# A change to a kernel

A Trainium2 kernel in raw Bass. Each change is traced through the code before it is run; then its result is given, and at the end why.

## The inputs

From the reference program:

~~~python
kernel_name = 'mk_decoder_preln_d1_seqx_r2_2b562a'
~~~

The reference program's inputs, by name, type and shape:

~~~text
x: float32 [2, 2048, 512]
ctx_1024: float32 [2, 128, 512]
mask_SxS2_bk0: bool [2048, 128]
L0_attn_w_fc: float32 [512, 512]
L0_attn_w_proj: float32 [512, 512]
L0_attn_ln_g: float32 [512]
L0_attn_ln_b: float32 [512]
L0_xattn_Wq: float32 [512, 1024]
L0_xattn_Wk: float32 [512, 1024]
L0_xattn_Wv: float32 [512, 1024]
L0_xattn_Wo: float32 [1024, 512]
L0_ffn_gate_w: float32 [512, 32]
L0_ffn_shared_gate_w: float32 [512, 1024]
L0_ffn_shared_up_w: float32 [512, 1024]
L0_ffn_shared_down_w: float32 [1024, 512]
L0_ffn_routed_gate_w: float32 [32, 512, 1024]
L0_ffn_routed_up_w: float32 [32, 512, 1024]
L0_ffn_routed_down_w: float32 [32, 1024, 512]
~~~

## The kernel

This version passes the check below. Parts that the changes do not touch are left out, as marked.

~~~python
from contextlib import ExitStack
import concourse.bass as bass
from concourse import mybir
TOK, C, P = 4096, 512, 128
NB = 2
KC = C // P
TILES = TOK // P
GT = 4
GTOK = GT * P
GROUPS = TOK // GTOK
EPS = 1e-5
class Link:
    def __init__(self, eng, sem, base=0):
        self.eng, self.sem, self.base, self.n = eng, sem, base, 0
    def __call__(self, ins):
        self.n += 1
        ins.then_inc(self.sem, 1)
        self.eng.wait_ge(self.sem, self.base + self.n)
# ... lines 19 to 29 left out
def self_attention(nc, ident, stats, x, w_fc, w_proj, ln_g, ln_b, x1, mybir, bass, ExitStack):
# ... lines 31 to 33 left out
    S = C * C // P
    SC = S // P
    NPAIR = SC // 2
    POOL_LOW = (1, 4, 6)
    NPL = len(POOL_LOW)
    x_t = x.rearrange("(t p) c -> p t c", p=P)
    x1_t = x1.rearrange("(t p) c -> p t c", p=P)
    with ExitStack() as ctx:
        sb = lambda n, s, d=F32: ctx.enter_context(nc.sbuf_tensor("a_" + n, s, d))
        ps = lambda n, s: ctx.enter_context(nc.psum_tensor("a_" + n, s, F32))
        sem = lambda n: ctx.enter_context(nc.semaphore("a_" + n))
# ... lines 45 to 61 left out
        names = ("ident0 ident w_in gb_in stat_in0 stat_in1 stat own_dve own_pool kv_t kvH kvL x_in0 x_in1 prep affined based"
                 " xt qH qL score relu pH p lowD lowP pv oT ot o1 out0 out1").split()
        s = {n: sem(n) for n in names}
        def pools(k, c):
            return NPL * k + sum(1 for m in POOL_LOW if m <= c)
        def dves(k, c):
            return (NPAIR - NPL) * k + sum(1 for m in range(c + 1) if m not in POOL_LOW)
        def wait_low(eng, k, c):
            if c < 0:
                k, c = k - 1, c + NPAIR
            if c in POOL_LOW:
                eng.wait_ge(s["lowP"], pools(k, c))
            else:
                eng.wait_ge(s["lowD"], dves(k, c))
        def groups(eng, body):
            body(0, True, False)
            with eng.Fori(1, GROUPS - 1) as g:
                body(g, False, False)
            body(GROUPS - 1, False, True)
        block = ctx.enter_context(nc.Block())
# ... lines 82 to 122 left out
        def _(pool):
            nc.gpsimd.memset(ident[:, :], 0.0).then_inc(s["ident0"], 1)
            pool.wait_ge(s["ident0"], 1)
            nc.gpsimd.affine_select(out=ident[:, :], in_=ident[:, :], compare_op=ALU.not_equal, fill=1.0,
                                    base=0, pattern=[[-1, P]], channel_multiplier=1).then_inc(s["ident"], 1)
# ... lines 128 to 135 left out
            def low(k, c):
                pool.wait_ge(s["pH"], NPAIR * k + c + 1)
                pool.wait_ge(s["p"], NPAIR * k + c + 1)
                nc.gpsimd.tensor_tensor(pL[:, c % 4, :, :], p[:, c % 2, :, :], pH[:, c % 4, :, :].bitcast(F32),
                                        ALU.subtract).then_inc(s["lowP"], 1)
# ... lines 141 to 143 left out
            def body(g, first, last):
                for h in range(NH):
                    k = g * NH + h
                    low(k, 1)
                    if not last:
                        affine(k + GT, Link(pool, s["own_pool"], k))
                    low(k, 4)
# ... lines 151 to 154 left out
                    low(k, 6)
            groups(pool, body)
        @block.scalar
        def _(act):
            def high(out, in_, func=ACT.Copy):
                return nc.scalar.activation(out, in_, func)
            for n in range(2 * KC):
                act.wait_ge(s["kv_t"], n + 1)
                dst = (kH, vH)[n // KC]
                high(dst[:, (n % KC) * KC:(n % KC + 1) * KC, :], kv[n % 2].rearrange("p (a c) -> p a c", a=KC)).then_inc(s["kvH"], 1)
            def q_high(g, t, h):
                act.wait_ge(s["xt"], t + 1)
                high(qH[:, bass.ds(g % 2, 1), :, h * P:(h + 1) * P].rearrange("p o h c -> p (o h) c"),
# ... lines 168 to 170 left out
            def out_copy(k, h):
                act.wait_ge(s["pv"], NPAIR * (k + 1))
                act.wait_ge(s["ot"], k) if not (isinstance(k, int) and k == 0) else None
                high(oT[:, :], pO[h % 2][:, :]).then_inc(s["oT"], 1)
            def body(g, first, last):
                for h in range(NH):
                    k = g * NH + h
                    for c in range(NPAIR):
# ... lines 179 to 183 left out
                        high(r[:, c % 2, :, :], pS[c % 2][:, :, :], ACT.Relu).then_inc(s["relu"], 1)
# ... lines 185 to 187 left out
                        high(pH[:, c % 4, :, :], r[:, c % 2, :, :], ACT.Square).then_inc(s["pH"], 1)
# ... lines 189 to 195 left out
        def _(dve):
# ... lines 197 to 216 left out
            for n in range(2 * KC):
                dve.wait_ge(s["kvH"], n + 1)
                high, low = ((kH, kL), (vH, vL))[n // KC]
                m = slice((n % KC) * KC, (n % KC + 1) * KC)
                nc.vector.tensor_tensor(low[:, m, :], kv[n % 2].rearrange("p (a c) -> p a c", a=KC),
                                        high[:, m, :].bitcast(F32), ALU.subtract).then_inc(s["kvL"], 1)
# ... lines 223 to 258 left out
            def body(g, first, last):
                for h in range(NH):
                    k = g * NH + h
                    for c in range(NPAIR):
# ... lines 263 to 269 left out
                        if c not in POOL_LOW:
                            dve.wait_ge(s["pH"], n + 1)
                            dve.wait_ge(s["p"], n + 1)
                            nc.vector.tensor_tensor(pL[:, c % 4, :, :], p[:, c % 2, :, :],
                                                    pH[:, c % 4, :, :].bitcast(F32), ALU.subtract).then_inc(s["lowD"], 1)
# ... lines 275 to 290 left out
        def _(pe):
            pe.wait_ge(s["ident"], 1)
            pe.wait_ge(s["w_in"], 32)
            for n in range(2 * KC):
                if n >= 2:
                    pe.wait_ge(s["kvL"], n - 1)
                for cb in range(KC):
                    j = n % KC
                    src = wf[:, cb, j * P:(j + 1) * P] if n < KC else wp[:, j, cb * P:(cb + 1) * P]
                    t = nc.tensor.transpose(kv[n % 2][:, cb * P:(cb + 1) * P], src, ident[:, :])
                t.then_inc(s["kv_t"], 1)
            def x_transpose(t, first):
# ... lines 303 to 305 left out
                for h in range(NH):
                    m = nc.tensor.transpose(pX[:, h, :], qn[:, h * P:(h + 1) * P], ident[:, :])
# ... lines 308 to 320 left out
            def out_transpose(k, first):
# ... lines 322 to 324 left out
                for t in range(GT):
                    m = nc.tensor.transpose(pT[:, t, :], oT[:, t * P:(t + 1) * P], ident[:, :])
                m.then_inc(s["ot"], 1)
            def body(g, first, last):
                pe.wait_ge(s["qL"], GT * g + GT)
                for h in range(NH):
                    k = g * NH + h
                    for c in range(NPAIR):
# ... lines 333 to 336 left out
                        for i in range(2):
                            m = 2 * c + i
                            at = (bass.ds(g % 2, 1), h, slice(None))
                            last_m = split_matmuls(nc, pS[c % 2][:, i, :], (kH[:, m, :], kL[:, m, :]),
                                                   tuple(q[(slice(None), *at)].rearrange("p o c -> p (o c)") for q in (qH, qL)),
# ... lines 342 to 357 left out
def wait(eng, sem, value):
    if not (isinstance(value, int) and value <= 0):
        eng.wait_ge(sem, value)
def split_weights(nc, ctx, tag, parts, mybir):
    F32 = mybir.dt.float32
    SLOTS = 3
    stage = ctx.enter_context(nc.sbuf_tensor(tag + "stage", [128, SLOTS, 1024], F32))
    arrived = [ctx.enter_context(nc.semaphore(f"{tag}w_in{i}")) for i in range(SLOTS)]
    high_done = ctx.enter_context(nc.semaphore(tag + "w_high"))
    low_done = ctx.enter_context(nc.semaphore(tag + "w_low"))
# ... lines 368 to 374 left out
    def high(act, start=0, stop=len(parts)):
        for n in range(start, stop):
            src, hi, _ = parts[n]
            act.wait_ge(arrived[n % SLOTS], 16 * (n // SLOTS + 1))
            nc.scalar.activation(hi, shaped(stage[:, n % SLOTS, :], hi), mybir.ActivationFunctionType.Copy).then_inc(high_done, 1)
    def low(dve, start=0, stop=len(parts)):
        for n in range(start, stop):
            src, hi, lo = parts[n]
            dve.wait_ge(high_done, n + 1)
            nc.vector.tensor_tensor(lo, shaped(stage[:, n % SLOTS, :], lo), hi.bitcast(F32),
                                    mybir.AluOpType.subtract).then_inc(low_done, 1)
    return load, high, low, low_done
# ... lines 387 to 394 left out
def cross_attention(nc, ident, stats, x1, ctx_in, mask, Wq, Wk, Wv, Wo, x2, mybir, bass, ExitStack):
# ... lines 396 to 409 left out
    with ExitStack() as keep:
        sbk = lambda n, s, d=F32: keep.enter_context(nc.sbuf_tensor("b_" + n, s, d))
# ... lines 412 to 416 left out
        with ExitStack() as ctx:
            sb = lambda n, s, d=F32: ctx.enter_context(nc.sbuf_tensor("b_" + n, s, d))
            ps = lambda n, s: ctx.enter_context(nc.psum_tensor("b_" + n, s, F32))
# ... lines 420 to 427 left out
            s = {n: ctx.enter_context(nc.semaphore("bs_" + n)) for n in
                 "c_in zero ct cH cL k_ps kH kL k_out0 k_out1 v_ps vH vL".split()}
# ... lines 430 to 435 left out
            load, high, low, low_done = split_weights(nc, ctx, "bs_", parts, mybir)
            block = ctx.enter_context(nc.Block())
# ... lines 438 to 454 left out
            def _(act):
                copy = lambda out, in_: nc.scalar.activation(out, in_, ACT.Copy)
                for i in range(2):
                    act.wait_ge(s["ct"], i + 1)
                    copy(cH[:, 2 * i:2 * i + 2, :, :], pC[i][:, :, :, :]).then_inc(s["cH"], 1)
                high(act, 0, KC)
                act.wait_ge(s["zero"], 2)
                for j in range(NPAIR):
                    high(act, KC + j // 2, KC + (j + 1) // 2)
                    act.wait_ge(s["k_ps"], j + 1)
                    for i in range(2):
                        row = slice(i * HD, (i + 1) * HD)
                        copy(kH[row, j, i, :], pK[j % 2][row, 0, :])
                    wait(act, s[f"k_out{j % 2}"], 32 * (j // 2))
                    copy(k1[0][:, j % 2, :], pK[j % 2][:, 1, :]).then_inc(s["kH"], 1)
                act.wait_ge(s["zero"], 4)
                for n in range(2 * NB):
                    high(act, 2 * KC + 2 * n, 2 * KC + 2 * n + 2)
                    act.wait_ge(s["v_ps"], n + 1)
                    b, half = divmod(n, 2)
                    for i in range(2):
                        m = copy(vH[:, b, half * NPAIR // 2:(half + 1) * NPAIR // 2, i, i * HD:(i + 1) * HD], pV[n % 2][:, :, i, :])
                    m.then_inc(s["vH"], 1)
            @block.vector
            def _(dve):
                sub = lambda out, in_, hi: nc.vector.tensor_tensor(out, in_, hi.bitcast(F32), ALU.subtract)
                for i in range(2):
                    dve.wait_ge(s["cH"], i + 1)
                    sub(cL[:, 2 * i:2 * i + 2, :, :], pC[i][:, :, :, :], cH[:, 2 * i:2 * i + 2, :, :]).then_inc(s["cL"], 1)
                low(dve, 0, KC)
                for j in range(NPAIR):
                    low(dve, KC + j // 2, KC + (j + 1) // 2)
                    dve.wait_ge(s["kH"], j + 1)
                    for i in range(2):
                        row = slice(i * HD, (i + 1) * HD)
                        sub(kL[row, j, i, :], pK[j % 2][row, 0, :], kH[row, j, i, :])
                    wait(dve, s[f"k_out{j % 2}"], 32 * (j // 2))
                    sub(k1[1][:, j % 2, :], pK[j % 2][:, 1, :], k1[0][:, j % 2, :]).then_inc(s["kL"], 1)
                dve.wait_ge(s["zero"], 4)
                for n in range(2 * NB):
                    low(dve, 2 * KC + 2 * n, 2 * KC + 2 * n + 2)
                    dve.wait_ge(s["vH"], n + 1)
                    b, half = divmod(n, 2)
                    for i in range(2):
                        at = (slice(None), b, slice(half * NPAIR // 2, (half + 1) * NPAIR // 2), i, slice(i * HD, (i + 1) * HD))
                        m = sub(vL[at], pV[n % 2][:, :, i, :], vH[at])
                    m.then_inc(s["vL"], 1)
            @block.tensor
            def _(pe):
                pe.wait_ge(s["c_in"], 16)
                for a in range(KC):
                    for b in range(NB):
                        m = nc.tensor.transpose(pC[a // 2][:, a % 2, b, :], cx[:, b, a * P:(a + 1) * P], ident[:, :])
# ... lines 508 to 526 left out
        with ExitStack() as ctx:
            sb = lambda n, s, d=F32: ctx.enter_context(nc.sbuf_tensor("b_" + n, s, d))
            ps = lambda n, s: ctx.enter_context(nc.psum_tensor("b_" + n, s, F32))
# ... lines 530 to 536 left out
            S = sb("S", [P, 2, SUB, KEYS])
# ... lines 538 to 544 left out
            s = {n: ctx.enter_context(nc.semaphore("b_" + n)) for n in
                 ("m_in own k_in x_in0 x_in1 r_in0 r_in1 bias normed xt xH xL q_ps qH qL score masked nmax exp rinv prob"
                  " tp tH tL pv aH aL wo res seen out0 out1").split()}
            def groups(eng, body):
                for b in range(NB):
                    body(b * BG, b, max(b - 1, 0), b == 0, False)
                    end = (b + 1) * BG - (b == NB - 1)
                    with eng.Fori(b * BG + 1, end) as g:
                        body(g, b, b, False, False)
                body(GROUPS - 1, NB - 1, NB - 1, False, True)
            block = ctx.enter_context(nc.Block())
# ... lines 556 to 655 left out
            def _(dve):
                sub = lambda out, in_, hi: nc.vector.tensor_tensor(out, in_, hi.bitcast(F32), ALU.subtract)
# ... lines 658 to 664 left out
                def x_low(t, i):
                    dve.wait_ge(s["xH"], t + 1)
                    at = (slice(None), slice(None), slice(i * P, (i + 1) * P))
                    sub(xL[at], pX[i % 2], xH[at]).then_inc(s["xL"], 1)
# ... lines 669 to 688 left out
                def t_low(m):
                    dve.wait_ge(s["tH"], m + 1)
                    sub(tL[:, :, :], pT[:, :, :], tH[:, :, :]).then_inc(s["tL"], 1)
                def a_low(m, j):
                    dve.wait_ge(s["aH"], m + 1)
                    sub(aL[:, j, :], pO[:, :], aH[:, j, :]).then_inc(s["aL"], 1)
# ... lines 695 to 713 left out
                for i in range(GT):
                    x_low(i, i)
# ... lines 716 to 718 left out
                def body(g, b, pb, first, last):
                    for j in range(NPAIR):
# ... lines 721 to 727 left out
                        if not last:
                            for i in {NPAIR - 2: (0, 1), NPAIR - 1: (2, 3)}.get(j, ()):
                                x_low(GT * g + GT + i, i)
# ... lines 731 to 749 left out
            def _(pe):
                def x_transpose(t, i, g):
# ... lines 752 to 756 left out
                    for a in range(KC):
                        m = nc.tensor.transpose(pX[i % 2][:, a, :], xn[:, i % 2, a * P:(a + 1) * P], ident[:, :])
# ... lines 759 to 772 left out
                def p_transpose(m, j):
                    pe.wait_ge(s["prob"], m + 1)
                    wait(pe, s["tL"], m)
                    for i in range(2):
                        for t in range(GT):
                            last = nc.tensor.transpose(pT[:, i, t * P:(t + 1) * P], S[:, j % 2, 2 * t + i, :], ident[:, :])
# ... lines 779 to 832 left out
def shared_experts(nc, ident, stats, x2, gate_w, Wg, Wu, Wd, onehot, xs, base_out, mybir, bass, ExitStack):
    F32, F32R = mybir.dt.float32, mybir.dt.float32r
    ALU, ACT, AX = mybir.AluOpType, mybir.ActivationFunctionType, mybir.AxisListType
    EXP = gate_w.shape[1]
    IC = Wg.shape[1] // P
    x2_t, xs_t, out_t = (a.rearrange("(t p) c -> p t c", p=P) for a in (x2, xs, base_out))
    with ExitStack() as ctx:
        sb = lambda n, s, d=F32: ctx.enter_context(nc.sbuf_tensor("c_" + n, s, d))
        ps = lambda n, s: ctx.enter_context(nc.psum_tensor("c_" + n, s, F32))
# ... lines 842 to 849 left out
        sg, h = sb("sg", [P, 2, GTOK]), sb("h", [P, 2, GTOK])
# ... lines 851 to 857 left out
        s = {n: ctx.enter_context(nc.semaphore("c_" + n)) for n in
             ("ramp g_in rH rL x_in0 x_in1 r_in0 r_in1 normed xt xH xL gate up sig gated h hH hL logit top own score xs xs_out"
              " down sum out0 out1").split()}
# ... lines 861 to 869 left out
        def groups(eng, body):
            body(0, True, False)
            with eng.Fori(1, GROUPS - 1) as g:
                body(g, False, False)
            body(GROUPS - 1, False, True)
        block = ctx.enter_context(nc.Block())
        row = lambda a, t: a[:, bass.ds(t, 1), :].rearrange("p o c -> p (o c)")
        @block.sync
        def _(sp):
# ... lines 879 to 888 left out
            def body(g, first, last):
                sp.wait_ge(s["xs"], g + 1)
                sp.dma_start(xs_t[:, bass.ds(g * GT, GT), :], xo[:, :, :]).then_inc(s["xs_out"], 16)
                for i in range(GT):
# ... lines 893 to 896 left out
                    wait(sp, s["sum"], t - 1)
# ... lines 898 to 901 left out
            def store(t, i):
                sp.wait_ge(s["sum"], t + 1)
# ... lines 904 to 912 left out
        def _(act):
# ... lines 914 to 922 left out
            def body(g, first, last):
                for i in range(IC):
# ... lines 925 to 927 left out
                    nc.scalar.activation(sg[:, i % 2, :], pG[i % 2][:, :], ACT.Sigmoid).then_inc(s["sig"], 1)
# ... lines 929 to 942 left out
        def _(dve):
            sub = lambda out, in_, hi: nc.vector.tensor_tensor(out, in_, hi.bitcast(F32), ALU.subtract)
# ... lines 945 to 950 left out
            def x_low(t, i):
                dve.wait_ge(s["xH"], t + 1)
                at = (slice(None), slice(None), slice(i * P, (i + 1) * P))
                sub(xL[at], pX[:, :, :], xH[at]).then_inc(s["xL"], 1)
# ... lines 955 to 983 left out
            for i in range(GT):
                x_low(i, i)
# ... lines 986 to 988 left out
            def body(g, first, last):
                for i in range(IC):
                    n = IC * g + i
                    dve.wait_ge(s["sig"], n + 1)
                    nc.vector.tensor_tensor(sg[:, i % 2, :], sg[:, i % 2, :], pG[i % 2][:, :], ALU.mult).then_inc(s["gated"], 1)
# ... lines 994 to 996 left out
                    nc.vector.tensor_tensor(h[:, i % 2, :], sg[:, i % 2, :], pU[i % 2][:, :], ALU.mult).then_inc(s["h"], 1)
# ... lines 998 to 1002 left out
                    sub(hL[:, i, :], h[:, i % 2, :], hH[:, i, :]).then_inc(s["hL"], 1)
# ... lines 1004 to 1008 left out
                for i in range(GT):
                    if not last:
                        x_low(GT * g + GT + i, i)
# ... lines 1012 to 1017 left out
                    nc.vector.tensor_tensor(o3[:, i % 2, :], pD[i % 2][:, :], xr[:, i % 2, :], ALU.add).then_inc(s["sum"], 1)
            groups(dve, body)
        @block.tensor
        def _(pe):
            def x_transpose(t, i):
                pe.wait_ge(s["normed"], t + 1)
                wait(pe, s["xL"], t)
                for a in range(KC):
                    m = nc.tensor.transpose(pX[:, a, :], x3[:, i, a * P:(a + 1) * P], ident[:, :])
                m.then_inc(s["xt"], 1)
            for i in range(GT):
                x_transpose(i, i)
            def hidden(out, wH, wL, i, count):
                for a in range(KC):
                    at = (slice(None), a, slice(i * P, (i + 1) * P))
                    m = split_matmuls(nc, out, (wH[at], wL[at]), (xH[:, a, :], xL[:, a, :]), a == 0, a == KC - 1)
                m.then_inc(count, 1)
            def logits(g):
                pe.wait_ge(s["own"], SL + RL * g)
                for t in range(GT):
                    for a in range(KC):
                        at = (slice(None), a, slice(t * P, (t + 1) * P))
                        m = split_matmuls(nc, pR[:, t, :], (xH[at], xL[at]), (rH[:, a, :], rL[:, a, :]), a == 0, a == KC - 1)
                m.then_inc(s["logit"], 1)
            def body(g, first, last):
                pe.wait_ge(s["xL"], GT * g + GT)
                if first:
                    pe.wait_ge(s["rL"], 1)
                    pe.wait_ge(low_done, KC)
                for i in range(IC):
                    n = IC * g + i
                    wait(pe, s["h"], n - 1)
                    hidden(pG[i % 2][:, :], wgH, wgL, i, s["gate"])
                    if first and i == 0:
                        pe.wait_ge(low_done, 2 * KC)
                    hidden(pU[i % 2][:, :], wuH, wuL, i, s["up"])
                    if i == 0:
                        logits(g)
                for i in range(GT):
                    t = GT * g + i
                    if not last:
                        x_transpose(t + GT, i)
                    if first and i == 0:
                        pe.wait_ge(low_done, len(parts))
                    wait(pe, s["sum"], t - 1)
                    for c in range(IC):
                        if i == 0:
                            pe.wait_ge(s["hL"], IC * g + c + 1)
                        at = (slice(None), c, slice(i * P, (i + 1) * P))
                        m = split_matmuls(nc, pD[i % 2][:, :], (hH[at], hL[at]), (wdH[:, c, :], wdL[:, c, :]), c == 0, c == IC - 1)
                    m.then_inc(s["down"], 1)
            groups(pe, body)
def routing_tables(nc, onehot, index, table, weights, mybir, ExitStack):
    F32, BF, I32 = mybir.dt.float32, mybir.dt.bfloat16, mybir.dt.int32
    ALU, AX = mybir.AluOpType, mybir.AxisListType
    EXP = onehot.shape[2]
    NSLOT, NIDX = table.shape[2], index.shape[1]
    with ExitStack() as ctx:
        sb = lambda n, s, d=F32: ctx.enter_context(nc.sbuf_tensor("r_" + n, s, d))
        ps = lambda n, s: ctx.enter_context(nc.psum_tensor("r_" + n, s, F32))
        tri, ones = sb("tri", [P, P], BF), sb("ones", [P, P], BF)
        rampi, lanei = sb("rampi", [P, P], I32), sb("lanei", [P, 1], I32)
        ramp, lane, thr = sb("ramp", [P, P]), sb("lane", [P, 1]), sb("thr", [P, EXP - 1])
        A, B = sb("A", [P, TILES, EXP]), sb("B", [P, TILES, EXP])
        cmp_n, cmp_s = sb("cmp_n", [P, EXP, EXP - 1]), sb("cmp_s", [P, NSLOT + 1, EXP])
        n_e, ea, eb, st128 = sb("n_e", [P, EXP]), sb("ea", [P, EXP]), sb("eb", [P, EXP]), sb("st128", [P, EXP])
        pos, posr, posq = sb("pos", [P, TILES]), sb("posr", [P, TILES]), sb("posq", [P, TILES])
        pi, pt = sb("pi", [P, TILES], I32), sb("pt", [P, TILES], I32)
        inrow, inslot = sb("inrow", [P, TILES, P], BF), sb("inslot", [P, TILES, 3, NIDX], BF)
        e_of, act_f, idx_f = sb("e_of", [P, NSLOT + 1]), sb("act_f", [P, NSLOT]), sb("idx_f", [P, NIDX])
        pR, pT = ps("pR", [P, 2, TILES // 2, EXP]), ps("pT", [P, 2, TILES // 2, EXP])
        pI = ps("pI", [P, 3, NIDX])
        s = {n: ctx.enter_context(nc.semaphore("r_" + n)) for n in "ones tri rampi own counted placed indexed".split()}
        block = ctx.enter_context(nc.Block())
        @block.sync
        def _(sp):
            for n in range(weights.pieces):
                weights.load(sp, 0, n)
        @block.scalar
        def _(act):
            for n in range(weights.pieces):
                weights.high(act, nc.scalar.copy, 0, n)
        @block.gpsimd
        def _(pool):
            nc.gpsimd.memset(ones[:, :], 1.0).then_inc(s["ones"], 1)
            nc.gpsimd.iota(rampi[:, :], pattern=[[1, P]], base=0, channel_multiplier=0).then_inc(s["rampi"], 1)
            nc.gpsimd.iota(lanei[:, :], pattern=[[0, 1]], base=0, channel_multiplier=1).then_inc(s["rampi"], 1)
# ... lines 1105 to 1112 stand in the diff
            half = TILES // 2
            for i in range(2):
                nc.tensor.matmul(pR[:, i, :, :], tri[:, :], onehot[:, i * half:(i + 1) * half, :], start=True, stop=True)
            for i in range(2):
                m = nc.tensor.matmul(pT[:, i, :, :], ones[:, :], onehot[:, i * half:(i + 1) * half, :], start=True, stop=True)
            m.then_inc(s["counted"], 1)
            pe.wait_ge(s["placed"], 1)
            for t in range(TILES):
                m = nc.tensor.matmul(pI[:, :, :], inrow[:, t, :], inslot[:, t, :, :], start=t == 0, stop=t == TILES - 1)
            m.then_inc(s["indexed"], 1)
        @block.vector
        def _(dve):
            v = nc.vector
            link = Link(dve, s["own"])
            flat = lambda a: a.rearrange("p i t e -> p (i t) e")
            dve.wait_ge(s["rampi"], 2)
            link(v.tensor_copy(ramp[:, :], rampi[:, :]))
            link(v.tensor_copy(lane[:, :], lanei[:, :]))
            link(v.tensor_scalar(thr[:, :], ramp[:, 1:EXP], float(P), None, ALU.mult))
            dve.wait_ge(s["counted"], 1)
            link(v.tensor_copy(A[:, :, :], flat(pT[:, :, :, :])))
            def running(a, b, n, axis_len):
                d = 1
                while d < axis_len:
                    v.tensor_copy(b[:, 0:d], a[:, 0:d])
                    link(v.tensor_tensor(b[:, d:], a[:, d:], a[:, 0:axis_len - d], ALU.add))
                    a, b, d = b, a, 2 * d
                return a
            incl = running(A, B, TILES, TILES)
            link(v.tensor_tensor(cmp_n[:, :, :], incl[:, TILES - 1, :].unsqueeze(2).to_broadcast([P, EXP, EXP - 1]),
                                 thr[:, :].unsqueeze(1).to_broadcast([P, EXP, EXP - 1]), ALU.is_gt))
            link(v.tensor_reduce(n_e[:, :], cmp_n[:, :, :], axis=AX.X, op=ALU.add))
            link(v.tensor_scalar(n_e[:, :], n_e[:, :], 1.0, None, ALU.add))
            link(v.tensor_copy(ea[:, :], n_e[:, :]))
            end = running(ea, eb, EXP, EXP)
            link(v.tensor_tensor(st128[:, :], end[:, :], n_e[:, :], ALU.subtract))
            link(v.tensor_scalar(st128[:, :], st128[:, :], float(P), None, ALU.mult))
            other = B if incl is A else A
            link(v.tensor_tensor(other[:, :, :], incl[:, :, :], flat(pT[:, :, :, :]), ALU.subtract))
            link(v.tensor_tensor(other[:, :, :], other[:, :, :], flat(pR[:, :, :, :]), ALU.add))
            link(v.tensor_tensor(other[:, :, :], other[:, :, :], st128[:, :].unsqueeze(1).to_broadcast([P, TILES, EXP]), ALU.add))
            link(v.tensor_tensor(other[:, :, :], other[:, :, :], onehot[:, :, :], ALU.mult))
            link(v.tensor_reduce(pos[:, :], other[:, :, :], axis=AX.X, op=ALU.add))
            link(v.tensor_copy(pi[:, :], pos[:, :]))
            link(v.tensor_single_scalar(pt[:, :], pi[:, :], P - 1, op=ALU.bitwise_and))
            link(v.tensor_copy(posr[:, :], pt[:, :]))
            link(v.tensor_single_scalar(pi[:, :], pi[:, :], P.bit_length() - 1, op=ALU.logical_shift_right))
            link(v.tensor_copy(posq[:, :], pi[:, :]))
            link(v.tensor_tensor(inrow[:, :, :], posr[:, :].unsqueeze(2).to_broadcast([P, TILES, P]),
                                 ramp[:, :].unsqueeze(1).to_broadcast([P, TILES, P]), ALU.is_equal))
            link(v.tensor_tensor(inslot[:, :, 0, :], posq[:, :].unsqueeze(2).to_broadcast([P, TILES, NIDX]),
                                 ramp[:, 0:NIDX].unsqueeze(1).to_broadcast([P, TILES, NIDX]), ALU.is_equal))
            link(v.tensor_scalar(inslot[:, :, 1, :], inslot[:, :, 0, :], lane[:, 0:1], None, ALU.mult))
            link(v.tensor_tensor(inslot[:, :, 2, :], inslot[:, :, 0, :], ramp[:, 0:TILES].unsqueeze(2).to_broadcast([P, TILES, NIDX]), ALU.mult))
            v.tensor_copy(idx_f[:, :], ramp[:, 0:NIDX]).then_inc(s["placed"], 1)
            link(v.tensor_tensor(cmp_s[:, :, :], ramp[:, 0:NSLOT + 1].unsqueeze(2).to_broadcast([P, NSLOT + 1, EXP]),
                                 end[:, :].unsqueeze(1).to_broadcast([P, NSLOT + 1, EXP]), ALU.is_ge))
            link(v.tensor_reduce(e_of[:, :], cmp_s[:, :, :], axis=AX.X, op=ALU.add))
            link(v.tensor_copy(table[:, 1, :], e_of[0:1, 0:NSLOT]))
            link(v.tensor_copy(table[:, 2, :], end[0:1, EXP - 1:EXP].to_broadcast([1, NSLOT])))
            link(v.tensor_tensor(act_f[:, :], e_of[:, 1:NSLOT + 1], e_of[:, 0:NSLOT], ALU.subtract))
            link(v.scalar_tensor_tensor(out=act_f[:, :], in0=e_of[:, 0:NSLOT], scalar=float(EXP - 1), in1=act_f[:, :],
                                        op0=ALU.is_lt, op1=ALU.mult))
            link(v.scalar_tensor_tensor(out=act_f[:, :], in0=e_of[:, 0:NSLOT], scalar=float(EXP), in1=act_f[:, :],
                                        op0=ALU.is_lt, op1=ALU.add))
            link(v.tensor_copy(table[:, 0, :], act_f[0:1, :]))
            dve.wait_ge(s["indexed"], 1)
            link(v.tensor_scalar(idx_f[:, :], pI[:, 0, :], -float(TOK), float(TOK), ALU.mult, ALU.add))
            link(v.tensor_tensor(idx_f[:, :], idx_f[:, :], pI[:, 1, :], ALU.add))
            link(v.scalar_tensor_tensor(out=idx_f[:, :], in0=pI[:, 2, :], scalar=float(P), in1=idx_f[:, :], op0=ALU.mult, op1=ALU.add))
            link(v.tensor_copy(index[:, :], idx_f[:, :]))
class ExpertWeights:
    def __init__(self, nc, ctx, Wg, Wu, Wd, mybir, bass):
        F32, F32R = mybir.dt.float32, mybir.dt.float32r
        self.nc, self.Wg, self.Wu, self.Wd, self.bass, self.F32, self.sub = nc, Wg, Wu, Wd, bass, F32, mybir.AluOpType.subtract
# ... lines 1188 to 1210 stand in the diff
        one = lambda w: w[self.bass.ds(e, 1), :, :].rearrange("o (a p) n -> (o a) p n", p=P)
        if n < self.gate_up:
            a, columns = n % KC, slice(n // KC * self.half, (n // KC + 1) * self.half)
            for i, w in enumerate((self.Wg, self.Wu)):
                sp.dma_start(self.raw[:, n, i, :], one(w)[a, :, columns]).then_inc(self.arrived[n], 16)
        else:
            a = 2 * (n - self.gate_up)
# ... lines 1218 to 1229 stand in the diff
    EXP, _, IW = weights.Wg.shape
    IC = IW // P
    HALF = weights.half
# ... lines 1233 to 1240 stand in the diff
    with ExitStack() as ctx:
        sb = lambda n, s, d=F32: ctx.enter_context(nc.sbuf_tensor("d_" + n, s, d))
        ps = lambda n, s: ctx.enter_context(nc.psum_tensor("d_" + n, s, F32))
        xg, bg, og = sb("xg", [P, C]), sb("bg", [P, C]), sb("og", [P, C])
        ix, ib, iw = (sb(n, [P, 1], I32) for n in ("ix", "ib", "iw"))
        xH, xL = (sb(n, [P, KC, P], F32R) for n in ("xH", "xL"))
        sg, h = sb("sg", [P, 2, HALF]), sb("h", [P, 2, HALF])
        hH, hL = (sb(n, [P, IC, P], F32R) for n in ("hH", "hL"))
        pG = [ps(f"pG{i}", [P, HALF]) for i in range(2)]
        pU = [ps(f"pU{i}", [P, HALF]) for i in range(2)]
        pT = [ps(f"pT{i}", [P, IC // 2, P]) for i in range(2)]
        pX, pD = ps("pX", [P, KC, P]), ps("pD", [P, C])
        names = ("zero ix ib iw x_in b_in turn xt xH xL silu h ht hH hL used sum").split()
        s = {n: ctx.enter_context(nc.semaphore("d_" + n)) for n in names}
        def slots(eng, body):
            look = lambda i, t, top: eng.value_load(table[0:1, i, bass.ds(t, 1)], min_val=0, max_val=top)
            with eng.Fori(0, table.shape[2] // BLOCK) as b:
                with eng.If(look(0, b * BLOCK, 2) > 0):
                    with eng.Fori(0, BLOCK) as i:
                        t = b * BLOCK + i
                        kind = look(0, t, 2)
                        with eng.If(kind == 1):
                            body(t, look(1, t, EXP), False)
                        with eng.If(kind == 2):
                            body(t, look(1, t, EXP), True)
        def after(t, n):
            return PIECES * t + len(AHEAD) + (0 if n in AHEAD else ORDER.index(n) + 1)
        block = ctx.enter_context(nc.Block())
        @block.sync
        def _(sp):
            with sp.Fori(1, EXP) as e:
                for n in range(PIECES):
                    wait_low(sp, e - 1, n)
                    weights.load(sp, e, n)
        @block.gpsimd
        def _(pool):
            indirect = bass.IndirectOffsetOnAxis
            bound = pool.to_reg(TOK - 1)
            for a in (xg, bg):
                nc.gpsimd.memset(a[:, :], 0.0).then_inc(s["zero"], 1)
            pool.wait_ge(s["zero"], 2)
            def indirect_dma(count, **how):
                pool.indirect_dma_start(bounds_check=bound, oob_is_err=False, **how).then_inc(count, 16)
            def gather_x(t, copied, count, arrived):
                nc.gpsimd.tensor_copy(ix[:, :], index[:, bass.ds(t, 1)]).then_inc(copied, 1)
                pool.wait_ge(s["zero"], 2)
                pool.wait_ge(copied, count)
                indirect_dma(arrived, out=xg[:, :], out_offset=None, in_=xs, in_offset=indirect(ap=ix[:, 0:1], axis=0))
            def gather_base(t):
                nc.gpsimd.tensor_copy(ib[:, :], index[:, bass.ds(t, 1)]).then_inc(s["ib"], 1)
                pool.wait_ge(s["zero"], 2)
                pool.wait_ge(s["ib"], t + 1)
                indirect_dma(s["b_in"], out=bg[:, :], out_offset=None, in_=base, in_offset=indirect(ap=ib[:, 0:1], axis=0))
            nc.gpsimd.memset(iw[:, :], 0).then_inc(s["iw"], 1)
            pool.wait_ge(s["iw"], 1)
            gather_x(0, s["zero"], 3, s["turn"])
            gather_base(0)
            pool.wait_ge(s["turn"], 16)
# ... lines 1299 to 1308 stand in the diff
                pool.wait_ge(s["turn"], 16 * t + 16)
                nc.gpsimd.tensor_copy(iw[:, :], index[:, bass.ds(t, 1)]).then_inc(s["iw"], 1)
                pool.wait_ge(s["zero"], 2)
                pool.wait_ge(s["iw"], t + 2)
                pool.wait_ge(s["sum"], t + 2)
                indirect_dma(s["turn"], out=out, out_offset=indirect(ap=iw[:, 0:1], axis=0), in_=og[:, :], in_offset=None)
                pool.wait_ge(s["b_in"], 16 * t + 16)
                gather_base(t + 1)
            slots(pool, body)
            used = pool.value_load(table[0:1, 2, 0:1], min_val=EXP, max_val=table.shape[2] - 1)
            pool.wait_ge(s["turn"], 16 * used + 16)
            pool.wait_ge(s["b_in"], 16 * used + 16)
            pool.wait_ge(s["x_in"], 16 * used + 16)
        @block.scalar
        def _(act):
            def x_high(t):
# ... lines 1325 to 1330 stand in the diff
                        if split:
                            act.wait_ge(s["used"], after(t, n))
                            weights.high(act, nc.scalar.copy, e + 1, n)
                def silu(n):
                    act.wait_ge(s["used"], after(t, KC * (n + 1) - 1))
                    nc.scalar.activation(sg[:, n, :], pG[n][:, :], ACT.Silu).then_inc(s["silu"], 1)
                def h_high(n):
                    act.wait_ge(s["ht"], 2 * t + n + 1)
# ... lines 1339 to 1352 stand in the diff
            sub = lambda out, in_, hi: nc.vector.tensor_tensor(out, in_, hi.bitcast(F32), ALU.subtract)
# ... lines 1354 to 1367 stand in the diff
                    dve.wait_ge(s["silu"], 2 * t + n + 1)
                    dve.wait_ge(s["h"], 2 * t + 2)
                    nc.vector.tensor_tensor(h[:, n, :], sg[:, n, :], pU[n][:, :], ALU.mult).then_inc(s["h"], 1)
# ... lines 1371 to 1386 stand in the diff
                dve.wait_ge(s["sum"], t + 1)
                nc.vector.tensor_tensor(og[:, :], pD[:, :], bg[:, :], ALU.add).then_inc(s["sum"], 1)
                low(10, 11)
            slots(dve, body)
        @block.tensor
        def _(pe):
            def x_transpose(arrived, count):
                pe.wait_ge(arrived, count)
                for a in range(KC):
                    m = nc.tensor.transpose(pX[:, a, :], xg[:, a * P:(a + 1) * P], ident[:, :])
                m.then_inc(s["xt"], 1)
            x_transpose(s["turn"], 16)
            def gate_up(e, half, chunks):
                for a in chunks:
                    n = half * KC + a
                    wait_low(pe, e, n)
                    for x, w, first, last in ((xH, wH, a == 0, False), (xH, wL, False, False), (xL, wH, False, a == KC - 1)):
                        for j, bank in enumerate((pG, pU)):
                            m = nc.tensor.matmul(bank[half][:, :], x[:, a, :], w[:, n, j, :], start=first, stop=last)
                    m.then_inc(s["used"], 1)
            pe.wait_ge(s["xL"], 1)
            pe.wait_ge(s["h"], 2)
            gate_up(0, 0, AHEAD)
            def body(t, e, split):
                def h_transpose(half):
                    pe.wait_ge(s["h"], 2 * t + 2 + half + 1)
                    for c in range(IC // 2):
                        m = nc.tensor.transpose(pT[half][:, c, :], h[:, half, c * P:(c + 1) * P], ident[:, :])
                    m.then_inc(s["ht"], 1)
                def down(n):
                    wait_low(pe, e, n)
                    pe.wait_ge(s["hL"], 2 * t + (n - GU) // (DN // 2) + 1)
                    for i in range(2):
                        c = 2 * (n - GU) + i
                        m = split_matmuls(nc, pD[:, :], (hH[:, c, :], hL[:, c, :]), (wH[:, n, i, :], wL[:, n, i, :]), c == 0, c == IC - 1)
                    m.then_inc(s["used"], 1)
                gate_up(e, 0, range(KC // 2, KC))
                gate_up(e, 1, range(KC - 1))
                h_transpose(0)
                gate_up(e, 1, (KC - 1,))
                x_transpose(s["x_in"], 16 * t + 16)
                pe.wait_ge(s["sum"], t + 1)
                down(GU)
                down(GU + 1)
                h_transpose(1)
                pe.wait_ge(s["xL"], t + 2)
                gate_up(e + 1 if split else e, 0, AHEAD)
                down(GU + 2)
                down(GU + 3)
            slots(pe, body)
def decoder_layer(nc, x, ctx_in, mask, w_fc, w_proj, ln_g, ln_b, Wq, Wk, Wv, Wo, gate_w, sg_w, su_w, sd_w, rg_w, ru_w, rd_w, out):
    F32 = mybir.dt.float32
    x1, x2, xs, base = (nc.dram_tensor(n, (TOK, C), F32, kind="Internal").ap() for n in ("x1", "x2", "xs", "base"))
    slots = 2 * (TOK // P)
    experts = gate_w.shape[1]
    with ExitStack() as ctx:
        ident = ctx.enter_context(nc.sbuf_tensor("ident", [P, P], F32))
        stats = ctx.enter_context(nc.sbuf_tensor("stats", [P, TILES, KC, 6], F32))
        self_attention(nc, ident, stats, x, w_fc, w_proj, ln_g, ln_b, x1, mybir, bass, ExitStack)
        cross_attention(nc, ident, stats, x1, ctx_in, mask, Wq, Wk, Wv, Wo, x2, mybir, bass, ExitStack)
        onehot = ctx.enter_context(nc.sbuf_tensor("onehot", [P, TILES, experts], mybir.dt.bfloat16))
        index = ctx.enter_context(nc.sbuf_tensor("index", [P, slots + 2], mybir.dt.int32))
        table = ctx.enter_context(nc.sbuf_tensor("table", [1, 3, slots], mybir.dt.int32))
        shared_experts(nc, ident, stats, x2, gate_w, sg_w, su_w, sd_w, onehot, xs, base, mybir, bass, ExitStack)
        weights = ExpertWeights(nc, ctx, rg_w, ru_w, rd_w, mybir, bass)
        routing_tables(nc, onehot, index, table, weights, mybir, ExitStack)
        routed_experts(nc, ident, xs, base, weights, index, table, out, mybir, bass, ExitStack)
_INS = ["x", "ctx_1024", "mask_SxS2_bk0", "L0_attn_w_fc", "L0_attn_w_proj", "L0_attn_ln_g", "L0_attn_ln_b",
        "L0_xattn_Wq", "L0_xattn_Wk", "L0_xattn_Wv", "L0_xattn_Wo", "L0_ffn_gate_w", "L0_ffn_shared_gate_w",
        "L0_ffn_shared_up_w", "L0_ffn_shared_down_w", "L0_ffn_routed_gate_w", "L0_ffn_routed_up_w", "L0_ffn_routed_down_w"]
def kernel(**inputs):
    import numpy as np
    import concourse.bacc as bacc
    from concourse.bass_utils import run_bass_kernel_spmd
    nc = bacc.Bacc("TRN2", target_bir_lowering=False, num_devices=1)
    arrays, args = {}, []
    for name in _INS:
        a = np.ascontiguousarray(inputs[name])
        if name == "x":
            a = a.reshape(TOK, C)
# ... lines 1467 to 1472 left out
~~~

## The check

Each version is built for the chip and then run in the instruction-level simulator with its race detector on. The run must end, and the outputs must be finite and agree with the reference within bounds. A version can fail by a data race, a semaphore race, a deadlock, NaN or inf, wrong values, a read of memory that it has not written, or a refusal by the build. The simulator fills memory that was never written with NaN and refuses most reads of bytes that still belong to an earlier tile. The race detector takes semaphore waits and drains, with what follows from them, as order. Queue order serves between TensorE's matmuls and transposes, except in the row-tile case below; on another engine it does not order a compute instruction's write after an earlier compute instruction's read, whatever the distance. It also counts as data races, when nothing orders them, two engines on one PSUM bank and 32-partition quadrant, reads included; two matmuls from different row tiles of one tiling mode into one bank and quadrant; and two Pool instructions in which different Q7 cores both read or both write the same 16 partitions, the cores being counted from each operand's start partition. A wait on an engine's compute instruction covers its earlier compute instructions. Most reads of SBUF or PSUM bytes last written under another tensor's name are refused, padding included.

## Change 1, to the kernel above

~~~diff
--- before.py
+++ after.py
@@ -1105,8 +1105,6 @@
             pool.wait_ge(s["ones"], 1)
             nc.gpsimd.affine_select(out=tri[:, :], in_=ones[:, :], compare_op=ALU.is_gt, fill=0.0,
                                     base=0, pattern=[[1, P]], channel_multiplier=-1).then_inc(s["tri"], 1)
-            for n in range(weights.pieces):
-                weights.low(pool, nc.gpsimd, 0, n)
         @block.tensor
         def _(pe):
             pe.wait_ge(s["tri"], 1)
@@ -1188,23 +1186,14 @@
         self.half = Wg.shape[2] // 2
         self.gate_up = 2 * KC
         self.pieces = self.gate_up + Wg.shape[2] // P // 2
-        self.pool_low = (3, 7)
-        self.dve_high = ()
         sb = lambda n, d: ctx.enter_context(nc.sbuf_tensor("e_" + n, [P, self.pieces, 2, self.half], d))
         self.raw, self.wH, self.wL = sb("raw", F32), sb("wH", F32R), sb("wL", F32R)
-        self.s = {n: ctx.enter_context(nc.semaphore("e_" + n)) for n in "highA highD lowD lowP".split()}
+        self.s = {n: ctx.enter_context(nc.semaphore("e_" + n)) for n in "high low".split()}
         self.arrived = [ctx.enter_context(nc.semaphore(f"e_w_in{n}")) for n in range(self.pieces)]
-    def _count(self, members, complement, e, n):
-        group = [m for m in range(self.pieces) if (m in members) != complement]
-        return len(group) * e + sum(1 for m in group if m <= n)
-    def high_count(self, n):
-        return self.s["highD" if n in self.dve_high else "highA"]
-    def low_count(self, n):
-        return self.s["lowP" if n in self.pool_low else "lowD"]
     def wait_high(self, eng, e, n):
-        eng.wait_ge(self.high_count(n), self._count(self.dve_high, n not in self.dve_high, e, n))
+        eng.wait_ge(self.s["high"], self.pieces * e + n + 1)
     def wait_low(self, eng, e, n):
-        eng.wait_ge(self.low_count(n), self._count(self.pool_low, n not in self.pool_low, e, n))
+        eng.wait_ge(self.s["low"], self.pieces * e + n + 1)
     def wait_raw(self, eng, e, n):
         eng.wait_ge(self.arrived[n], (32 if n < self.gate_up else 16) * (e + 1))
     def load(self, sp, e, n):
@@ -1218,12 +1207,12 @@
             sp.dma_start(self.raw[:, n, :, :], one(self.Wd)[a:a + 2, :, :].rearrange("a p n -> p a n")).then_inc(self.arrived[n], 16)
     def high(self, eng, copy, e, n):
         self.wait_raw(eng, e, n)
-        copy(self.wH[:, n, :, :], self.raw[:, n, :, :]).then_inc(self.high_count(n), 1)
+        copy(self.wH[:, n, :, :], self.raw[:, n, :, :]).then_inc(self.s["high"], 1)
     def low(self, eng, unit, e, n):
         self.wait_raw(eng, e, n)
         self.wait_high(eng, e, n)
         unit.tensor_tensor(self.wL[:, n, :, :], self.raw[:, n, :, :], self.wH[:, n, :, :].bitcast(self.F32),
-                           self.sub).then_inc(self.low_count(n), 1)
+                           self.sub).then_inc(self.s["low"], 1)
 def routed_experts(nc, ident, xs, base, weights, index, table, out, mybir, bass, ExitStack):
     F32, F32R, I32 = mybir.dt.float32, mybir.dt.float32r, mybir.dt.int32
     ALU, ACT = mybir.AluOpType, mybir.ActivationFunctionType
@@ -1233,8 +1222,6 @@
     BLOCK = 8
     GU, PIECES = weights.gate_up, weights.pieces
     DN = PIECES - GU
-    POOL_LOW = weights.pool_low
-    DVE_LOW = tuple(n for n in range(PIECES) if n not in POOL_LOW)
     AHEAD = (0, 1)
     ORDER = (2, 3, 4, 5, 6, 7, 8, 9, *AHEAD, 10, 11)
     wH, wL, wait_low = weights.wH, weights.wL, weights.wait_low
@@ -1299,10 +1286,6 @@
             pool.wait_ge(s["xt"], 1)
             gather_x(1, s["ix"], 1, s["x_in"])
             def body(t, e, split):
-                if split:
-                    for n in POOL_LOW:
-                        pool.wait_ge(s["used"], after(t, n))
-                        weights.low(pool, nc.gpsimd, e + 1, n)
                 pool.wait_ge(s["x_in"], 16 * t + 16)
                 pool.wait_ge(s["xt"], t + 2)
                 gather_x(t + 2, s["ix"], t + 2, s["x_in"])
@@ -1325,6 +1308,7 @@
                 act.wait_ge(s["xt"], t + 1)
                 nc.scalar.copy(xH[:, :, :], pX[:, :, :]).then_inc(s["xH"], 1)
             x_high(0)
+            nc.scalar.activation(sg[0:1, 0, 0:1], ident[0:1, 0:1], ACT.Silu)
             def body(t, e, split):
                 def high(*pieces):
                     for n in pieces:
@@ -1339,14 +1323,14 @@
                     nc.scalar.copy(hH[:, 4 * n:4 * n + 4, :], pT[n][:, :, :]).then_inc(s["hH"], 1)
                 high(0, 1)
                 silu(0)
-                high(2, 3, 4)
+                high(2)
                 h_high(0)
-                high(5)
+                high(3)
                 silu(1)
                 x_high(t + 1)
-                high(6, 7)
+                high(4, 5)
                 h_high(1)
-                high(8, 9, 10, 11)
+                high(6, 7, 8, 9, 10, 11)
             slots(act, body)
         @block.vector
         def _(dve):
@@ -1354,14 +1338,18 @@
             def x_low(t):
                 dve.wait_ge(s["xH"], t + 1)
                 sub(xL[:, :, :], pX[:, :, :], xH[:, :, :]).then_inc(s["xL"], 1)
-            x_low(0)
             for n in range(2):
                 nc.vector.memset(h[:, n, :], 0.0).then_inc(s["h"], 1)
             nc.vector.memset(og[:, :], 0.0).then_inc(s["sum"], 1)
+            for n in range(KC + 2):
+                weights.low(dve, nc.vector, 0, n)
+            x_low(0)
+            for n in range(KC + 2, PIECES):
+                weights.low(dve, nc.vector, 0, n)
             def body(t, e, split):
                 def low(*pieces):
                     for n in pieces:
-                        if split and n in DVE_LOW:
+                        if split:
                             dve.wait_ge(s["used"], after(t, n))
                             weights.low(dve, nc.vector, e + 1, n)
                 def gate(n):
@@ -1371,16 +1359,16 @@
                 def h_low(n):
                     dve.wait_ge(s["hH"], 2 * t + n + 1)
                     sub(hL[:, 4 * n:4 * n + 4, :], pT[n][:, :, :], hH[:, 4 * n:4 * n + 4, :]).then_inc(s["hL"], 1)
-                low(0)
+                low(0, 1)
                 gate(0)
-                low(1, 2, 4)
+                low(2)
                 h_low(0)
-                low(5)
+                low(3)
                 gate(1)
                 x_low(t + 1)
-                low(6)
+                low(4, 5)
                 h_low(1)
-                low(8, 9)
+                low(6, 7, 8, 9)
                 dve.wait_ge(s["used"], PIECES * (t + 1) + len(AHEAD))
                 dve.wait_ge(s["b_in"], 16 * t + 16)
                 dve.wait_ge(s["turn"], 16 * t + 16)
~~~

### Trace

1. Hunks in order.
   - Routing Pool block: the expert-0 `weights.low(pool, ...)` loop goes.
   - `ExpertWeights`: four counters become `high` and `low`. Wait values become `pieces*e+n+1`.
   - `high` and `low` increment those two semaphores.
   - `POOL_LOW` and `DVE_LOW` go. The Pool body loses its split lows.
   - Act prologue gains `activation(sg[0:1, 0, 0:1], ident[0:1, 0:1], ACT.Silu)`, with no increment.
   - Act body: high order is now 0,1 | 2 | 3 | 4,5 | 6..11.
   - DVE prologue: memsets, lows 0..5, `x_low(0)`, lows 6..11.
   - DVE body: low order is now 0,1 | 2 | 3 | 4,5 | 6..9, then the old `low(10, 11)`.

2. Do the new counts match? `gate_up` = 8, and AHEAD plus ORDER give 12 pieces. `wait_low(e, n)` is 12e+n+1, which is right only if lows complete in ascending n. Expert 0: DVE does 0..5 then 6..11, giving 1..12. A split does 0,1,2,3,4,5,6,7,8,9,10,11, giving 13..24. Highs: the routing block does 0..11 on Act, and a split does 0..11 in order. Each semaphore has one incrementing engine, so no other increment can meet a wait. The counts agree.

3. Is any wait left over from the removed Pool work? PE and SP both go through `wait_low`, now fed by DVE. SP loads expert 1 piece n after `wait_low(sp, 0, n)`, values 1..12, which the DVE prologue supplies. `arrived[0]` reaches 32 for e=0 and only goes on to 64 after low(0,0), which itself needed 32 and `high` >= 1. Raw is overwritten only after both of its readers, because low waits on high. That is ordered.

4. Can the prologue stall? DVE lows 0..5 need raw and highs from the routing block, where Act does all twelve without depending on lows. The memsets come first and raise `h` to 2 and `sum` to 1. `x_low(0)` waits for `xH` 1, which needs `xt` 1 from PE after `turn` 16 from Pool's gather. Pool depends on no low. PE then waits for `xL` 1 and `h` 2, and uses pieces 0 and 1. Pieces 6..11 follow with no further dependence on PE. The prologue proceeds.

5. Split trip at t=0, e=0. Act high(0,1) waits for `used` 2, supplied by the AHEAD uses, and for raw of expert 1.
   - silu(0) waits for `used` 4, after pieces 2 and 3. High(2) waits for 3. h_high(0) waits for `ht` 1.
   - DVE low(0,1) and gate(0) give `h` 3, so PE transposes half 0 after pieces 4..6.
   - DVE low(2) and h_low(0) give `hL` 1. Act high(3) needs 4, and silu(1) needs 8, met by piece 7.
   - PE x_transpose waits for `x_in` 16, then down(8) and down(9) use `hL` 1. `used` reaches 10.
   - DVE low(3), gate(1) and x_low(1) follow, with x_high(1) coming from `xt` 2.
   - High and low 4,5 need `used` 5 and 6. h_high(1) needs `ht` 2, after gate(1) gave `h` 4. h_low(1) gives `hL` 2.
   - PE waits for `xL` 2 and `low` 14, both already issued ahead, then uses pieces 10 and 11, for which `hL` 2 arrives.
   - High 6..11 need at most `used` 14, and DVE low(10,11) come after its wait for 14.
   No cycle appears. A middle split adds 12t to each `used` value with the same dependencies.

6. Non-split and last trips: `high` and `low` skip on every engine, and PE takes `e` rather than `e+1` for AHEAD. The low count stays at 12(e+1), so waits for expert e are already satisfied. SP's `Fori(1, EXP)` supplies one load set per advance of expert. Pool's remaining body contains no use of `split`, and its own counts for x_in, iw and b_in are untouched.

7. Could wH or wL be overwritten under PE? Piece 0 waits for `after(t,0)` = 12t+2, which covers its last use for slot t. Piece 6 waits for 12t+7, index 4 of ORDER. Both engines keep these waits. The DVE operands are SBUF with 128 partitions, as in its former lows, and both inputs start at partition 0.

8. The new activation: is its read good? `ident` was built in the first stage and is [P, P], so the [1, 1] read is initialized and the shapes agree. `sg` is declared in this stage, and the write covers one fp32 of row 0, slot 0. No one reads it before silu.

9. Is its write ordered with the next write of those bytes? `silu(0)` at t=0 writes `sg[:, 0, :]`, which includes that element. It waits for `used` >= 4. Those increments come from PE matmuls, whose predecessors are `xL` 1, `h` 2 and the `low` counts. `xL` follows `xH` 1, which is on `x_high(0)`, issued before the new activation. Expert-0 lows follow highs issued in the earlier block. None covers the new activation, because it carries no increment and the first one after it on Act does not feed `used` 4.

10. Might an intermediate Act instruction close it? On a non-split first slot, high(0,1) is skipped, so silu(0) is the next Act engine instruction. On a split first slot, high(0) increments `high` to 13, but `used` 4 needs only expert-0 lows. `act.wait_ge(arrived...)` concerns DMA from SP, gated on DVE lows of expert 0. Neither path brings back completion of the activation.

11. Does queue order suffice? The check grants queue order to TensorE, and takes waits and drains as order elsewhere. The Trainium skill's PSUM page calls the ScalarE queue FIFO, but its VectorE page measured a ScalarE accumulator output used as the next op's scale read stale without a semaphore, so FIFO is not completion. The code guards the similar pairs: the `h` memset by `dve.wait_ge(s["h"], 2*t + 2)`, the `og` memset by `sum`, and `iw` by `pool.wait_ge(s["iw"], 1)`. This pair has no such line. The value itself would be right under in-order writes.

12. Weighing: the counters, the deadlock walk and the weight reuse all close. What remains is the unguarded write-write pair on `sg[0, 0, 0]`, present on every schedule. The doubt is whether the detector flags two same-engine writes, since its stated rule names only a write after a read. The forecast is a data race between the warm-up Silu and the first `silu(0)`.

Verdict before the run: it fails with a data race (chance of passing: 42 in 100).

### Result

The version failed with a data race.

~~~text
RaceCondition: Single-core race (core 0)
WRITE(d_sg) without proper synchronization with prior op WRITE(d_sg) which is Activation instruction #1565, but this WRITE is only synchronized with Activation instructions through #1564.
Prior Instruction I-12550 : ACT Activation out=[dt.float32@d_sg_set:[[1024, 1], [1, 1]]] in=[dt.float32@ident_set:[[128, 1], [1, 1]], 0, 1, 0] func=ActivationFunctionType.Silu 
Current Instruction I-12670 : ACT Activation wait:S[d_used]>=R[Activation_tmp_12667] out=[dt.float32@d_sg_set:[[1024, 128], [1, 512]]] in=[dt.float32@d_pG0_set:[[512, 128], [1, 512]], 0, 1, 0] func=ActivationFunctionType.Silu  update:S[d_silu]++1
~~~

## Trying a fix

Step 9 found it. Prior write I-12550, Activation #1565, is the warm-up Silu; I-12670, which waits on `d_used`, is `silu(0)`, synchronized only through #1564. The warm-up needs its own increment and a ScalarE wait before the slots; a separate semaphore leaves the counts of `silu` and `zero` intact.

~~~diff
--- before.py
+++ after.py
@@ -1238,5 +1238,5 @@
         pT = [ps(f"pT{i}", [P, IC // 2, P]) for i in range(2)]
         pX, pD = ps("pX", [P, KC, P]), ps("pD", [P, C])
-        names = ("zero ix ib iw x_in b_in turn xt xH xL silu h ht hH hL used sum").split()
+        names = ("zero ix ib iw x_in b_in turn xt xH xL warm silu h ht hH hL used sum").split()
         s = {n: ctx.enter_context(nc.semaphore("d_" + n)) for n in names}
         def slots(eng, body):
@@ -1309,5 +1309,6 @@
                 nc.scalar.copy(xH[:, :, :], pX[:, :, :]).then_inc(s["xH"], 1)
             x_high(0)
-            nc.scalar.activation(sg[0:1, 0, 0:1], ident[0:1, 0:1], ACT.Silu)
+            nc.scalar.activation(sg[0:1, 0, 0:1], ident[0:1, 0:1], ACT.Silu).then_inc(s["warm"], 1)
+            act.wait_ge(s["warm"], 1)
             def body(t, e, split):
                 def high(*pieces):
~~~

The wait on `warm` puts completion of the warm-up before every `silu(0)`, on split and non-split slots alike. It cannot deadlock, since the warm-up waits on nothing that follows it. The change removed two semaphores and this adds one, so the total stays below the starting kernel's. The remaining risk is a second fault in the reordered highs and lows that the first message hid; their counts agree on recount. Chance of passing: 88 in 100.

The patched version passed the check.

The run confirms that an increment on the warm-up and a ScalarE wait close the race, and that no second fault was hidden behind it in the simulator; the patched version was not run on a chip. The patch cures the fault and keeps the whole change. It gives up any overlap of the warm-up with later ScalarE instructions. The same wait just before the first `silu(0)` would also serve.

## Why change 1 failed

The check takes semaphore waits and drains as order and, between compute instructions of one engine, grants queue order only to TensorE's matmuls and transposes, except in the row-tile case. The result shows that this holds for a write after a write on ScalarE too.

Before the change, the first `silu(0)` had no earlier write of `sg` to follow. In later slots its wait on `used` covered the old write through PE's wait on `h` and the wait on `silu` in front of the DVE multiply.

Whether a chip would be harmed is unclear: the Trainium skill's ScalarE and PSUM pages give overlapping back-to-back ACTIVATEs and a strict FIFO queue.

The trace in hindsight. The forecast of a data race was right, by the real cause. Steps 9 and 10 decided it: the activation "carries no increment", and neither a split nor a non-split first slot brings its completion back to `used` 4.

Step 2 has one slip: "AHEAD plus ORDER give 12 pieces". `ORDER` alone has 12 entries because it already contains `*AHEAD`; adding the two gives 14. The piece count 12 and the values 12e+n+1 stand.

The result settles step 12's doubt: the detector does flag two writes by the one ScalarE queue. The pass of the patched version supports the counter and deadlock walk in the simulator.

To carry over. When an instruction is added without an increment, such as a warm-up, check whether its output bytes are read or written later, or its input bytes written later, on that engine or another. For each such access, check that a wait ahead of it traces back to the added instruction or to a later compute instruction or drain of the same engine, or, for an access on that same engine, that a drain stands between. Between compute instructions of one engine, queue order alone serves only TensorE's matmuls and transposes, except in the check's row-tile case.
